# A change to a kernel

A Trainium2 kernel in Tile. Each change is traced through the code before it is run; then its result is given, and at the end why.

## The inputs

The reference program's inputs, by name, type and shape:

~~~text
x: float32 [3125, 256]
src: int32 [103125]
dst: int32 [103125]
edge_type_500: int32 [103125]
L0_gnn_mask_embed: float32 [256]
L0_gnn_Wl: float32 [3, 256, 256]
L0_gnn_Wr: float32 [3, 256, 256]
L0_gnn_b: float32 [3, 256]
L0_gnn_gamma: float32 [3, 256]
L0_gnn_beta: float32 [3, 256]
L0_gnn_rmean: float32 [3, 256]
L0_gnn_rvar: float32 [3, 256]
L0_ffn_gate_w: float32 [256, 16]
L0_ffn_gate_b: float32 [16]
L0_ffn_w1: float32 [16, 256, 512]
L0_ffn_b1: float32 [16, 512]
L0_ffn_w2: float32 [16, 512, 256]
L0_ffn_b2: float32 [16, 256]
L0_ffn_gamma: float32 [256]
L0_ffn_beta: float32 [256]
L1_gnn_relation_emb: float32 [500, 256]
L1_gnn_msg_w: float32 [4, 64, 64]
L1_gnn_msg_b: float32 [4, 64]
L1_gnn_upd_w: float32 [4, 64, 64]
L1_gnn_upd_b: float32 [4, 64]
L1_gnn_gate_w: float32 [1, 256]
L1_gnn_gate_b: float32 [1]
L1_ffn_Wr: float32 [256, 8]
L1_ffn_br: float32 [8]
L1_ffn_ln_g: float32 [8, 256]
L1_ffn_ln_b: float32 [8, 256]
L1_ffn_W1: float32 [8, 256, 1024]
L1_ffn_b1: float32 [8, 1024]
L1_ffn_W2: float32 [8, 1024, 256]
L1_ffn_b2: float32 [8, 256]
~~~

## The kernel

This version passes the check below. Parts that the changes do not touch are left out, as marked.

~~~python
import math
from contextlib import ExitStack
from itertools import islice
import concourse.bass as bass
import concourse.tile as tile
from concourse import mybir
from concourse._compat import with_exitstack
F32 = mybir.dt.float32
BF = mybir.dt.bfloat16
F16 = mybir.dt.float16
I32 = mybir.dt.int32
U32 = mybir.dt.uint32
AF = mybir.ActivationFunctionType
ALU = mybir.AluOpType
AX = mybir.AxisListType
PSUM = bass.MemoryType.PSUM
DRAM = bass.MemoryType.DRAM
P = 128
N = 3125
NB = 25
NP = NB * P
E = 103125
ET = 806
D = 256
KD = D // P
NREL = 500
EPS = 1e-5
TOP = 2
WT = 48
NS = 2 * NB + 2
def edge_windows():
    windows = []
    for b in range(NB):
# ... lines 34 to 42 left out
    return windows
def slot_tiles(b, sh):
    first = 2 * sh + 2 * (sh > b)
    return range(first, first + (4 if sh == b else 2))
def bcast(ap, n):
    return bass.AP(tensor=ap.tensor, offset=ap.offset, ap=[[0, P], [1, n]])
@with_exitstack
def gnn_moe_kernel(
    ctx: ExitStack,
    tc: tile.TileContext,
# ... lines 53 to 58 left out
):
# ... lines 60 to 62 left out
    const = ctx.enter_context(tc.tile_pool(name="const", bufs=1))
    dram = ctx.enter_context(tc.tile_pool(name="dram", bufs=1, space=DRAM))
    iota_n = const.tile([P, P], F32, name="iota_n")
    nc.gpsimd.iota(iota_n, pattern=[[1, P]], base=0, channel_multiplier=0,
                   allow_small_or_imprecise_dtypes=True)
    iota_p = const.tile([P, 1], F32, name="iota_p")
    nc.gpsimd.iota(iota_p, pattern=[[0, 1]], base=0, channel_multiplier=1,
                   allow_small_or_imprecise_dtypes=True)
    ident = const.tile([P, P], F32, name="ident")
    nc.vector.tensor_scalar(ident, iota_n, iota_p, None, op0=ALU.is_equal)
    before = const.tile([P, P], BF, name="before")
    nc.vector.tensor_scalar(before, iota_n, iota_p, None, op0=ALU.is_gt)
    ones = const.tile([P, P], BF, name="ones")
    nc.vector.memset(ones, 1.0)
    eps = const.tile([P, 1], F32, name="eps")
    nc.vector.memset(eps, EPS)
    xs = const.tile([P, NB, D], F32, name="xs")
    def layernorm(pool, src_of, dst_of, name):
        mv = pool.tile([P, NB, 2], F32, name=f"{name}_mv")
        for b in range(NB):
            st = pool.tile([P, 6], F32, name=f"{name}_st", bufs=4)
            nc.vector.bn_stats(st, src_of(b))
            nc.vector.bn_aggr(mv[:, b, :], st)
        sd = pool.tile([P, NB], F32, name=f"{name}_sd")
        nc.scalar.activation(sd, mv[:, :, 1], AF.Sqrt, bias=eps)
        rstd = pool.tile([P, NB], F32, name=f"{name}_rstd")
        nc.vector.reciprocal(rstd, sd)
        for b in range(NB):
            nc.vector.tensor_scalar(dst_of(b), src_of(b), mv[:, b, 0:1], rstd[:, b:b + 1],
                                    op0=ALU.subtract, op1=ALU.mult)
    def transpose(dst, rows, psum, name, step=1):
        pt = psum.tile([P, KD, P], F32, name=name)
        for k in range(KD):
            cols = rows[:, k * P:(k + 1) * P] if step == 1 else rows[:, k:D:KD]
            nc.tensor.transpose(pt[:, k, :], cols, ident)
        if dst is not None:
            nc.scalar.activation(dst, pt, AF.Copy)
        return pt
    graph = ctx.enter_context(ExitStack())
    edges = graph.enter_context(tc.tile_pool(name="edges", bufs=1))
    src_i = edges.tile([P, ET], I32, name="src_i")
    nc.sync.dma_start(src_i, src)
    dst_i = edges.tile([P, ET], I32, name="dst_i")
    nc.scalar.dma_start(dst_i, dst)
    et_i = edges.tile([P, ET], I32, name="et_i")
    nc.scalar.dma_start(et_i, etype)
    inv_dst = edges.tile([P, NB], F32, name="inv_dst")
    rs_dst = edges.tile([P, NB], F32, name="rs_dst")
    rs_src = edges.tile([P, NB], F32, name="rs_src")
    loops = edges.tile([1, 1], I32, name="loops")
    n_slow = None
    def split(pool, ids, hi, lo, add=0.0):
        for of, op, by, more in ((hi, ALU.logical_shift_right, 7, 0.0),
                                 (lo, ALU.bitwise_and, 127, add)):
            part = pool.tile([P, ET], I32, name="part", bufs=2)
            nc.vector.tensor_scalar(part, ids, by, None, op0=op)
            nc.vector.tensor_scalar(of, part, more, None, op0=ALU.add)
    def rsqrt_degree(pool, rs, deg):
        root = pool.tile([P, NB], F32, name="root", bufs=2)
        nc.scalar.activation(root, deg, AF.Sqrt)
        nc.vector.reciprocal(rs, root)
    def one_hot(pool, column, b, name="oh", bufs=8):
        oh = pool.tile([P, P], F32, name=name, bufs=bufs)
        nc.vector.tensor_scalar(oh, iota_n, column, float(-b * P), op0=ALU.subtract,
                                op1=ALU.is_equal)
        return oh
    def sum_all(width, fetch, column_of, scale, acc, work, psum, count):
        with tc.For_i(0, count, 1) as i:
            def column(a, dtype):
                c = work.tile([P, 1], dtype, name=f"far_column{dtype}", bufs=4)
                nc.vector.tensor_copy(c, a[:, bass.ds(i, 1)])
                return c
            rows = fetch(column)
            d = column(column_of, F32)
            for b in range(NB):
                oh = one_hot(work, d, b)
                ps = psum.tile([P, width], F32, name="ps", bufs=3)
                nc.tensor.matmul(ps, oh, rows, start=True, stop=True)
                if scale is None:
                    nc.vector.tensor_add(acc[:, b, :], ps, acc[:, b, :])
                else:
                    nc.vector.scalar_tensor_tensor(acc[:, b, :], ps, scale[:, b:b + 1],
                                                   acc[:, b, :], op0=ALU.mult, op1=ALU.add)
    def far_ends(pool, dst_f):
        hi_d = pool.tile([P, ET], F32, name="hi_d", bufs=1)
        part = pool.tile([P, ET], I32, name="part", bufs=1)
        nc.vector.tensor_scalar(part, dst_i, 7, None, op0=ALU.logical_shift_right)
        nc.vector.tensor_copy(hi_d, part)
        far = pool.tile([P, ET], F32, name="far", bufs=1)
        first_b = pool.tile([P, ET], F32, name="first_b", bufs=1)
        last_b = pool.tile([P, ET], F32, name="last_b", bufs=1)
        t = 0
        while t < ET:
            same = t
            while same < ET and buckets_of[same] == buckets_of[t]:
                same += 1
            nc.gpsimd.memset(first_b[:, t:same], float(buckets_of[t][0]))
            nc.gpsimd.memset(last_b[:, t:same], float(buckets_of[t][-1]))
            t = same
        nc.vector.tensor_tensor(first_b, hi_d, first_b, op=ALU.is_lt)
# ... lines 163 to 166 left out
        nc.vector.tensor_scalar(far, far, -1.0, None, op0=ALU.add)
        return far
    def sum_by_dst(width, fetch, scale, acc, dst_f, work, psum, finish):
        nc.vector.memset(acc, 0.0)
# ... lines 171 to 174 left out
        for t in range(ET):
            rows = fetch(lambda a, dtype: a[:, t:t + 1], t)
            for b in buckets_of[t]:
                lo, hi = windows[b]
                if t == lo:
                    sums[b] = psum.tile([P, width], F32, name="ps", bufs=3)
                oh = one_hot(work, dst_f[:, t:t + 1], b)
                nc.tensor.matmul(sums[b], oh, rows, start=t == lo, stop=t == hi - 1)
            for b in buckets_of[t]:
                if t == windows[b][1] - 1:
                    finish(b, sums.pop(b))
    def gather(pool, table, width, ids, name, bufs):
        rows = pool.tile([P, width], F32, name=name, bufs=bufs)
        nc.gpsimd.indirect_dma_start(out=rows, out_offset=None, in_=table,
                                     in_offset=bass.IndirectOffsetOnAxis(ap=ids, axis=0))
        return rows
    W = D + 1
    RG = 2
    assert ET % RG == 0
    r_rows = dram.tile([NREL, W], F32, name="r_rows")
    r_seq = [dram.tile([P, RG * W], F32, name=f"r_seq{i}") for i in range(ET // RG)]
    with tc.tile_pool(name="rel_pre", bufs=1) as pre:
        gw_sb = pre.tile([P, D], F32, name="gate_w")
        nc.sync.dma_start(gw_sb, bcast(g1_gw, D))
        gb_sb = pre.tile([P, 1], F32, name="gate_b")
        nc.sync.dma_start(gb_sb, bcast(g1_gb, 1))
        NR = NREL // 4
        rel = pre.tile([NR, 4, W], F32, name="rel")
        nc.sync.dma_start(rel[:, :, :D], g1_rel.rearrange("(g p) d -> p g d", p=NR))
        for g in range(4):
            prod = pre.tile([NR, 4, 64], F32, name="prod", bufs=2)
            dot = pre.tile([NR, 1], F32, name="dot", bufs=2)
# ... lines 207 to 213 left out
    next_r = iter(range(ET // RG))
    def fetch_relations(stage, n):
        for i in islice(next_r, n):
            rows = stage.tile([P, RG, W], F32, name="rel_rows")
            for j in range(RG):
                t = i * RG + j
                nc.gpsimd.indirect_dma_start(
                    out=rows[:, j, :], out_offset=None, in_=r_rows,
                    in_offset=bass.IndirectOffsetOnAxis(ap=et_i[:, t:t + 1], axis=0))
            nc.sync.dma_start(r_seq[i], rows.rearrange("p r w -> p (r w)"))
    cells = dram.tile([NB, P, NB * P], BF, name="cells")
    h = xs
    with ExitStack() as block:
        keep = block.enter_context(tc.tile_pool(name="g0_keep", bufs=1))
        ww = keep.tile([P, 3, KD, 2 * D], F32, name="ww")
        shift = keep.tile([P, 3 * D], F32, name="shift")
        raw_dst = keep.tile([P, NB], F32, name="raw_dst")
        fast = block.enter_context(ExitStack())
        rows_p = fast.enter_context(tc.tile_pool(name="g0_rows", bufs=1))
        part_hi = rows_p.tile([P, NB, 2, D], BF, name="part_hi")
        part_lo = rows_p.tile([P, NB, D + 2], BF, name="part_lo")
        own = rows_p.tile([P, NB, D], F32, name="own")
        work = fast.enter_context(tc.tile_pool(name="g0_work", bufs=2))
        def spread(b, layer, psum):
            hT = work.tile([P, KD, P], F32, name="hT")
            transpose(hT, h[:, b, :], psum, "pt")
            g = psum.tile([P, 2 * D], F32, name="g")
            for k in range(KD):
                nc.tensor.matmul(g, hT[:, k, :], ww[:, layer, k, :], start=k == 0,
                                 stop=k == KD - 1)
            nc.scalar.activation(part_hi[:, b, 0, :], g[:, :D], AF.Copy)
            rest = work.tile([P, D], F32, name="rest")
            nc.vector.tensor_sub(rest, g[:, :D], part_hi[:, b, 0, :])
            nc.scalar.activation(part_hi[:, b, 1, :], rest, AF.Copy)
            nc.vector.tensor_sub(part_lo[:, b, :D], rest, part_hi[:, b, 1, :])
            nc.vector.tensor_add(own[:, b, :], g[:, D:], shift[:, layer * D:(layer + 1) * D])
        def sums_of(b, cell, layer, psum):
            width = D + 1 if layer == 0 else D
            z = psum.tile([P, D + 1], F32, name="z")
            for sh in range(NB):
                nc.tensor.matmul(z[:, :width], cell[:, sh, :], part_lo[:, sh, :width],
                                 start=sh == 0, stop=False)
                for i in range(2):
                    nc.tensor.matmul(z[:, :D], cell[:, sh, :], part_hi[:, sh, i, :],
                                     start=False, stop=sh == NB - 1 and i == 1)
            return z
        def finish(b, z, layer):
            if layer == 0:
                nc.vector.tensor_copy(raw_dst[:, b:b + 1], z[:, D:])
                deg = work.tile([P, 1], F32, name="deg")
                nc.vector.tensor_scalar(deg, z[:, D:], 1.0, None, op0=ALU.max)
                nc.vector.reciprocal(inv_dst[:, b:b + 1], deg)
            zt = work.tile([P, D], F32, name="zt")
            nc.vector.scalar_tensor_tensor(zt, z[:, :D], inv_dst[:, b:b + 1], own[:, b, :],
                                           op0=ALU.mult, op1=ALU.add)
            if layer < 2:
                nc.vector.scalar_tensor_tensor(h[:, b, :], zt, 0.0, h[:, b, :],
                                               op0=ALU.max, op1=ALU.add)
            else:
                xt = work.tile([P, D], F32, name="xt")
                nc.scalar.dma_start(xt, x[b * P:(b + 1) * P, :])
                nc.vector.tensor_add(zt, zt, h[:, b, :])
                nc.vector.tensor_add(xs[:, b, :], xt, zt)
        with ExitStack() as first:
            one = first.enter_context(tc.tile_pool(name="g0_one", bufs=1))
            edge = first.enter_context(tc.tile_pool(name="g0_edge", bufs=1))
            key = edge.tile([P, ET], F16, name="key")
            s1 = edge.tile([P, ET], BF, name="s1")
            d1 = edge.tile([P, ET], BF, name="d1")
            at = edge.tile([P, ET], F16, name="at")
            cap = edge.tile([P, ET], F16, name="cap")
            with ExitStack() as prep:
                pre = prep.enter_context(tc.tile_pool(name="g0_pre", bufs=1))
                psum = prep.enter_context(tc.tile_pool(name="g0_preps", bufs=2, space=PSUM))
# ... lines 288 to 294 left out
                for name, ap in (("b", g0_b), ("gamma", g0_gamma), ("beta", g0_beta),
                                 ("rmean", g0_rmean), ("rvar", g0_rvar)):
                    bn[name] = pre.tile([P, 3 * D], F32, name=f"bn_{name}")
                    nc.scalar.dma_start(bn[name], bcast(ap, 3 * D))
                hi_s = pre.tile([P, ET], F16, name="hi_s")
                hi_d = pre.tile([P, ET], F16, name="hi_d")
# ... lines 301 to 309 left out
                gain = pre.tile([P, 3 * D], F32, name="gain")
# ... lines 311 to 315 left out
                for half in range(2):
                    for k in range(KD):
                        w = ww[:, :, k, half * D:(half + 1) * D]
                        nc.vector.tensor_mul(w, w, gain.rearrange("p (l n) -> p l n", l=3))
                layernorm(pre, lambda b: h[:, b, :], lambda b: h[:, b, :], "ln1")
                nc.sync.dma_start(h[0:1, 0, :], bass.AP(tensor=g0_mask.tensor,
                                                        offset=g0_mask.offset,
                                                        ap=[[D, 1], [1, D]]))
                nc.gpsimd.memset(part_lo[:, :, D:], 1.0)
                for b in range(NB):
                    spread(b, 0, psum)
            WC = WT // 3
            iota_cell = one.tile([P, NB, WT], F16, name="iota_cell")
            nc.gpsimd.iota(iota_cell, pattern=[[1, NB], [0, WT]], base=0, channel_multiplier=0,
                           allow_small_or_imprecise_dtypes=True)
            iota_tile = one.tile([P, NS, 2], F16, name="iota_tile")
            nc.gpsimd.iota(iota_tile, pattern=[[1, NS], [0, 2]], base=0, channel_multiplier=0,
                           allow_small_or_imprecise_dtypes=True)
            iota_0 = one.tile([P, P, 2], F16, name="iota_0")
            nc.gpsimd.iota(iota_0, pattern=[[1, P], [0, 2]], base=0, channel_multiplier=0,
                           allow_small_or_imprecise_dtypes=True)
            iota_1 = one.tile([P, P, 2], F16, name="iota_1")
            nc.gpsimd.iota(iota_1, pattern=[[1, P], [0, 2]], base=1, channel_multiplier=0,
                           allow_small_or_imprecise_dtypes=True)
            ident_bf = one.tile([P, P], BF, name="ident_bf")
            nc.vector.tensor_copy(ident_bf, ident)
            WS = WT + 2
            go_on = one.tile([P, NB, WS], F16, name="go_on")
            nc.gpsimd.memset(go_on, 1.0)
            nc.gpsimd.memset(go_on[:, :, :2], 0.0)
            member = [one.tile([P, NB, WS], F16, name=f"member{i}") for i in range(2)]
            for m in member:
                nc.gpsimd.memset(m[:, :, :2], 0.0)
            steps = first.enter_context(tc.tile_pool(name="g0_steps", bufs=2))
            psum = first.enter_context(tc.tile_pool(name="g0_ps1", bufs=1, space=PSUM))
            def two(ids):
                return ids.rearrange("p (a two) -> p a two", two=2)[:, :, None, :]
            def pairs(ids, n, table, name, room):
                oh = steps.tile([P, room // 2, P, 2], BF, name=name)
                nc.vector.tensor_tensor(
                    oh[:, :n // 2, :, :],
                    two(ids).to_broadcast([P, n // 2, P, 2]),
                    table[:, None, :, :].to_broadcast([P, n // 2, P, 2]), op=ALU.is_equal)
                return oh
            def rank(b):
                lo, hi = windows[b]
                m = member[b % 2]
                kb = steps.tile([P, WT], F16, name="kb")
                nc.vector.tensor_scalar(kb, key[:, lo:hi], float(-32 * b), None, op0=ALU.add)
                nc.vector.tensor_tensor(m[:, :, 2:], kb[:, None, :].to_broadcast([P, NB, WT]),
                                        iota_cell, op=ALU.is_equal)
                prior = psum.tile([P, NB, 4], F32, name="prior")
                for t in range(0, WT, 4):
                    nc.tensor.matmul(prior, before, m[:, :, 2 + t:6 + t], start=t == 0,
                                     stop=t == WT - 4)
                with nc.allow_low_precision(reason="counts, exact to 2048, more than any cell has"):
                    nc.vector.tensor_reduce(m[:, :, 1], prior, AX.X, ALU.add)
                upto = steps.tile([P, NB, WS], F16, name="upto", bufs=1)
                nc.vector.tensor_tensor_scan(
                    upto.rearrange("p a t -> p (a t)"), go_on.rearrange("p a t -> p (a t)"),
                    m.rearrange("p a t -> p (a t)"), 0.0, op0=ALU.mult, op1=ALU.add)
                nc.vector.tensor_mul(upto[:, :, 2:], upto[:, :, 2:], m[:, :, 2:])
                place = psum.tile([P, WT], F32, name="place")
                for sh in range(NB):
                    nc.tensor.matmul(place, ident_bf, upto[:, sh, 2:], start=sh == 0,
                                     stop=sh == NB - 1)
                ri = steps.tile([P, WT], I32, name="ri")
                nc.vector.tensor_scalar(ri, place, -1.0, None, op0=ALU.add)
                qi = steps.tile([P, WT], I32, name="qi")
                nc.vector.tensor_scalar(qi, ri, 7, 63, op0=ALU.logical_shift_right,
                                        op1=ALU.bitwise_and)
                slot = steps.tile([P, WT], F16, name="slot")
                nc.vector.scalar_tensor_tensor(slot, qi, -128.0, ri, op0=ALU.mult, op1=ALU.add)
                over = steps.tile([P, WT], F16, name="over")
                nc.vector.tensor_tensor(over, qi, cap[:, lo:hi], op=ALU.is_ge)
                to = steps.tile([P, WT], F16, name="to")
                nc.vector.scalar_tensor_tensor(to, over, 64.0, at[:, lo:hi], op0=ALU.mult,
                                               op1=ALU.add)
                nc.vector.tensor_add(to, to, qi)
                return slot, to
            def permute(b, slot, to):
                lo, _ = windows[b]
                ends = psum.tile([P, 2, NS], F32, name="ends")
                for t0 in range(0, WT, WC):
                    of = slice(t0, t0 + WC)
                    all_of = [P, WC // 2, NS, 2]
                    hit = steps.tile(all_of, BF, name="hit")
                    nc.vector.tensor_tensor(
                        hit, two(to[:, of]).to_broadcast(all_of),
                        iota_tile[:, None, :, :].to_broadcast(all_of), op=ALU.is_equal)
                    put = steps.tile([P, WC // 2, 2, NS, 2], BF, name="put")
                    for i, ids in enumerate((s1, d1)):
                        nc.vector.tensor_tensor(
                            put[:, :, i, :, :], hit,
                            two(ids[:, lo + t0:lo + t0 + WC]).to_broadcast(all_of), op=ALU.mult)
                    oh = pairs(slot[:, of], WC, iota_0, "oh_slot", WC)
                    for t in range(WC):
# ... lines 413 to 415 left out
                held = steps.tile([P, 2, NS], F16, name="held")
                nc.scalar.activation(held, ends, AF.Copy)
                return held
            def build(b, held):
                cell = steps.tile([P, NB, P], BF, name="cell", bufs=2)
                for group in (range(0, 8), range(8, 16), range(16, NB)):
                    tiles = [t for sh in group for t in slot_tiles(b, sh)]
                    oh = [pairs(held[:, i, tiles[0]:tiles[-1] + 1], len(tiles), iota_1,
                                f"oh_end{i}", 20) for i in range(2)]
                    for sh0 in range(group[0], group[-1] + 1, 4):
                        n = min(4, NB - sh0)
                        ps = psum.tile([P, 4, P], F32, name="block", bufs=2)
                        for sh in range(sh0, sh0 + n):
                            at_sh = slot_tiles(b, sh)
                            for t in at_sh:
                                u = t - tiles[0]
                                s_oh, d_oh = (o[:, u // 2, :, u % 2] for o in oh)
                                nc.tensor.matmul(ps[:, sh - sh0, :], s_oh, d_oh,
                                                 start=t == at_sh[0], stop=t == at_sh[-1])
                        nc.scalar.activation(cell[:, sh0:sh0 + n, :], ps[:, :n, :], AF.Copy)
                nc.scalar.dma_start(cells[b], cell.rearrange("p a q -> p (a q)"))
                return cell
            stage = first.enter_context(tc.tile_pool(name="rel_stage", bufs=4))
            fetch_relations(stage, 12)
            ranked, moved, built = {}, {}, {}
            for i in range(NB + 3):
                fetch_relations(stage, 5)
                if i < NB:
                    ranked[i] = rank(i)
                if 0 <= i - 1 < NB:
                    moved[i - 1] = permute(i - 1, *ranked.pop(i - 1))
                if 0 <= i - 2 < NB:
                    built[i - 2] = build(i - 2, moved.pop(i - 2))
                if 0 <= i - 3 < NB:
                    z = sums_of(i - 3, built.pop(i - 3), 0, psum)
                    finish(i - 3, z, 0)
        with ExitStack() as later:
            load = later.enter_context(tc.tile_pool(name="g0_load", bufs=4))
            stage = later.enter_context(tc.tile_pool(name="rel_stage2", bufs=8))
            psum = later.enter_context(tc.tile_pool(name="g0_ps2", bufs=2, space=PSUM))
            one = later.enter_context(tc.tile_pool(name="g0_deg", bufs=1))
            deg = one.tile([P, NB], F32, name="deg_dst")
            nc.vector.tensor_scalar(deg, raw_dst, 1.0, None, op0=ALU.max)
            rsqrt_degree(one, rs_dst, deg)
            row = one.tile([P, 1], F32, name="row")
            nc.vector.tensor_reduce(row, raw_dst, AX.X, ALU.add)
            ones_f = one.tile([P, 1], F32, name="ones_f")
            nc.vector.memset(ones_f, 1.0)
            some = psum.tile([1, 1], F32, name="some", bufs=1)
            nc.tensor.matmul(some, row, ones_f, start=True, stop=True)
            nc.vector.tensor_scalar(loops, some, float(ET * P), None, op0=ALU.not_equal)
            deg = one.tile([P, NB], F32, name="deg_src")
            nc.vector.memset(deg, 0.0)
            for layer in (1, 2):
                for b in range(NB):
                    spread(b, layer, psum)
                for b in range(NB):
                    cell = load.tile([P, NB, P], BF, name="cell2")
                    nc.scalar.dma_start(cell.rearrange("p a q -> p (a q)"), cells[b])
                    fetch_relations(stage, 4)
                    z = sums_of(b, cell, layer, psum)
                    if layer == 1:
                        d = work.tile([P, NB], F32, name="some_src")
                        nc.vector.tensor_reduce(d, cell, AX.X, ALU.add)
                        nc.vector.tensor_add(deg, deg, d)
                    finish(b, z, layer)
            nc.vector.tensor_scalar(deg, deg, 1.0, None, op0=ALU.max)
# ... lines 483 to 485 left out
        with ExitStack() as slow:
            one = slow.enter_context(tc.tile_pool(name="g0_slow", bufs=1))
            work = slow.enter_context(tc.tile_pool(name="g0_slow_work", bufs=3))
            psum = slow.enter_context(tc.tile_pool(name="g0_slow_ps", bufs=2, space=PSUM))
            dst_f = one.tile([P, ET], F32, name="dst_f0")
            table = dram.tile([NP, D], F32, name="h_rows")
            table_v = table.rearrange("(b p) d -> p b d", p=P)
            acc = one.tile([P, NB, D], F32, name="acc")
            deg = one.tile([P, 2, NB], F32, name="degs")
            with tc.For_i(0, n_slow, 1):
                nc.sync.dma_start(h, x.rearrange("(b p) d -> p b d", p=P))
                layernorm(one, lambda b: h[:, b, :], lambda b: h[:, b, :], "ln1b")
                nc.sync.dma_start(h[0:1, 0, :], bass.AP(tensor=g0_mask.tensor,
                                                        offset=g0_mask.offset,
# ... lines 500 to 502 left out
                for name, ids in (("d", dst_i), ("s", src_i)):
                    ends.append([one.tile([P, ET], F32, name=f"{part}_{name}")
# ... lines 505 to 507 left out
                with tc.For_i(0, ET, 1) as i:
                    for e in range(2):
                        oh = []
                        for part, n in zip(ends[e], (NB, P)):
                            c = work.tile([P, 1], F32, name="end_column", bufs=4)
                            nc.vector.tensor_copy(c, part[:, bass.ds(i, 1)])
                            oh.append(work.tile([P, n], F32, name=f"oh_{n}"))
                            nc.vector.tensor_scalar(oh[-1], iota_n[:, :n], c, None,
                                                    op0=ALU.is_equal)
                        ps = psum.tile([P, NB], F32, name="ps_deg")
# ... lines 518 to 523 left out
                for layer in range(3):
                    nc.sync.dma_start(table_v, h)
                    nc.vector.memset(acc, 0.0)
                    sum_all(D, lambda column: gather(work, table, D, column(src_i, I32), "rows", 3),
                            dst_f, None, acc, work, psum, ET)
                    for b in range(NB):
                        mean = work.tile([P, D], F32, name="mean")
                        nc.vector.tensor_scalar(mean, acc[:, b, :], inv_dst[:, b:b + 1], None,
                                                op0=ALU.mult)
                        z = psum.tile([P, D], F32, name="ps", bufs=3)
                        for half, rows in enumerate((mean, h[:, b, :])):
                            rT = work.tile([P, KD, P], F32, name="rT")
                            transpose(rT, rows, psum, "pt")
                            for k in range(KD):
                                nc.tensor.matmul(z, rT[:, k, :],
                                                 ww[:, layer, k, half * D:(half + 1) * D],
                                                 start=half == k == 0, stop=half == k == 1)
                        zt = work.tile([P, D], F32, name="zt")
# ... lines 542 to 548 left out
    TS = 2 * P
    def moe(tag, n_exp, hidden, gw, gb, w1, b1, w2, b2, act, ln, rows_of, x_rows, total,
# ... lines 551 to 554 left out
        with ExitStack() as block:
            keep = block.enter_context(tc.tile_pool(name=f"{tag}_keep", bufs=1))
            tok_g = keep.tile([P, nq], I32, name="tok_g")
            tok_s = keep.tile([P, nq], I32, name="tok_s")
            wt_q = keep.tile([P, nq], F32, name="wt_q")
            exp_i = keep.tile([1, nt], I32, name="exp_i")
            oh = keep.tile([3 * 32, nt], BF, name="oh")
            b2_sb = keep.tile([3 * 32, D], BF, name="b2_sb")
            b1_t = keep.tile([P, nj, nt], F32, name="b1_t")
            if ln is not None:
                ln_t = keep.tile([P, 2, KD, nt], F32, name="ln_t")
            with ExitStack() as route:
                one = route.enter_context(tc.tile_pool(name=f"{tag}_one", bufs=1))
                work = route.enter_context(tc.tile_pool(name=f"{tag}_rwork", bufs=3))
                psum = route.enter_context(tc.tile_pool(name=f"{tag}_rps", bufs=2, space=PSUM))
                gw_sb = one.tile([P, KD, n_exp], F32, name="gw_sb")
                nc.sync.dma_start(gw_sb, gw.rearrange("(k p) e -> p k e", p=P))
                gb_sb = one.tile([P, n_exp], F32, name="gb_sb")
                nc.sync.dma_start(gb_sb, bcast(gb, n_exp))
                b1_sb = one.tile([n_exp, hidden], F32, name="b1_sb")
                nc.sync.dma_start(b1_sb, b1)
                if ln is not None:
                    ln_sb = one.tile([n_exp, 2, D], F32, name="ln_sb")
                    for i in range(2):
                        nc.sync.dma_start(ln_sb[:, i, :], ln[i])
                b2_f = one.tile([3 * 32, D], F32, name="b2_f")
                b2_p = one.tile([3 * 32, D], BF, name="b2_p")
# ... lines 582 to 590 left out
                logits = one.tile([P, NB, n_exp], F32, name="logits")
                top_v = one.tile([P, NB, 8], F32, name="top_v")
                top_i = one.tile([P, NB, 8], U32, name="top_i")
                for b in range(NB):
                    rT = work.tile([P, KD, P], F32, name="rT")
                    transpose(rT, rows_of(b), psum, "pt")
                    pl = psum.tile([P, n_exp], F32, name="pl")
# ... lines 598 to 603 left out
                wt = one.tile([P, TOP, NB], F32, name="wt")
                gap = one.tile([P, NB], F32, name="gap")
# ... lines 606 to 608 left out
                top_f = one.tile([P, NB, TOP], F32, name="top_f")
                nc.vector.tensor_copy(top_f, top_i[:, :, :TOP])
                chose = [one.tile([P, NB, n_exp], F32, name=f"chose{c}") for c in range(TOP)]
# ... lines 612 to 615 left out
                either = one.tile([P, NB, n_exp], BF, name="either")
                nc.vector.tensor_add(either, chose[0], chose[1])
                rank = psum.tile([P, NB, n_exp], F32, name="rank", bufs=1)
                nc.tensor.matmul(rank, before, either, start=True, stop=True)
                n_of = psum.tile([P, NB, n_exp], F32, name="n_of", bufs=1)
                nc.tensor.matmul(n_of, ones, either, start=True, stop=True)
                pos = one.tile([P, NB + 1, n_exp], F32, name="pos")
# ... lines 623 to 625 left out
                tiles_i = one.tile([P, n_exp], I32, name="tiles_i")
                nc.vector.tensor_scalar(tiles_i, pos[:, NB, :], float(TS - 1), None, op0=ALU.add)
                nc.vector.tensor_scalar(tiles_i, tiles_i, 8, None, op0=ALU.logical_shift_right)
                tiles = one.tile([P, n_exp], F32, name="tiles")
                nc.vector.tensor_copy(tiles, tiles_i)
                end = one.tile([P, n_exp], F32, name="end")
# ... lines 632 to 634 left out
                start = one.tile([P, n_exp], F32, name="start")
                nc.vector.tensor_sub(start, end, tiles)
                nc.vector.tensor_scalar(start, start, float(TS), None, op0=ALU.mult)
                at = one.tile([P, NB, n_exp], F32, name="at")
# ... lines 639 to 641 left out
                slot_f = one.tile([P, TOP, NB], F32, name="slot_f")
# ... lines 643 to 645 left out
                slot_i = one.tile([P, TOP, NB], I32, name="slot_i")
                nc.vector.tensor_copy(slot_i, slot_f)
                part = one.tile([P, TOP, NB], I32, name="part")
                slot_hi = one.tile([P, TOP, NB], F32, name="slot_hi")
                slot_lo = one.tile([P, TOP, NB], F32, name="slot_lo")
# ... lines 651 to 654 left out
                token = one.tile([P, NB], F32, name="token")
                nc.gpsimd.iota(token, pattern=[[P, NB]], base=1, channel_multiplier=1,
                               allow_small_or_imprecise_dtypes=True)
                pq = psum.tile([P, 2, nq], F32, name="pq", bufs=1)
                for c in range(TOP):
                    all_of = [P, NB, nq]
                    hit = one.tile(all_of, F32, name="hit")
# ... lines 662 to 664 left out
                    put = one.tile([P, NB, 2, nq], F32, name="put")
# ... lines 666 to 669 left out
                    for b in range(NB):
                        lo = work.tile([P, P], F32, name="oh_lo")
# ... lines 672 to 676 left out
                none = one.tile([P, nq], F32, name="none")
                spare = one.tile([P, nt, TS // P], F32, name="spare")
# ... lines 679 to 686 left out
                done = one.tile([P, nt, n_exp], F32, name="done")
# ... lines 688 to 690 left out
                exp_t = one.tile([P, nt], F32, name="exp_t")
# ... lines 692 to 694 left out
                row_i = one.tile([3 * 32, 1], I32, name="row_i")
                nc.vector.tensor_copy(row_i, iota_p[:3 * 32, :])
                nc.vector.tensor_scalar(row_i, row_i, 31, None, op0=ALU.bitwise_and)
                row = one.tile([3 * 32, 1], F32, name="row")
                nc.vector.tensor_copy(row, row_i)
                nc.vector.tensor_scalar(oh, exp_t[:3 * 32, :], row, None, op0=ALU.is_equal)
                oh_f = one.tile([n_exp, nt], F32, name="oh_f")
                nc.vector.tensor_copy(oh_f, oh[:n_exp, :])
                for j in range(nj):
                    pb = psum.tile([P, nt], F32, name="pl")
                    nc.tensor.matmul(pb, b1_sb[:, j * P:(j + 1) * P], oh_f, start=True, stop=True)
                    nc.scalar.activation(b1_t[:, j, :], pb, AF.Copy)
                if ln is not None:
                    for i in range(2):
                        for k in range(KD):
                            pb = psum.tile([P, nt], F32, name="pl")
                            nc.tensor.matmul(pb, ln_sb[:, i, k:D:KD], oh_f, start=True, stop=True)
                            nc.scalar.activation(ln_t[:, i, k, :], pb, AF.Copy)
            with ExitStack() as run:
                wpool = run.enter_context(tc.tile_pool(name=f"{tag}_w", bufs=3))
                work = run.enter_context(tc.tile_pool(name=f"{tag}_work", bufs=3))
                psum = run.enter_context(tc.tile_pool(name=f"{tag}_ps", bufs=2, space=PSUM))
                for t in range(nt):
                    beside(t)
                    e = nc.sync.value_load(exp_i[0:1, t:t + 1], min_val=0, max_val=n_exp - 1)
                    w1_t = wpool.tile([P, 1, KD, hidden], F32, name="w1_t")
                    nc.sync.dma_start(w1_t, w1[bass.ds(e, 1), :, :].rearrange(
                        "e (p k) f -> p e k f", k=KD))
                    w2_t = wpool.tile([P, 1, nj, D], F32, name="w2_t")
                    nc.sync.dma_start(w2_t, w2[bass.ds(e, 1), :, :].rearrange(
                        "e (j p) d -> p e j d", p=P))
                    pt = psum.tile([P, KD, TS], F32, name="pt")
# ... lines 727 to 732 left out
                    xT = work.tile([P, KD, TS], F32, name="xT")
                    for k in range(KD):
                        if ln is None:
                            nc.vector.tensor_copy(xT[:, k, :], pt[:, k, :])
                        else:
                            nc.vector.tensor_scalar(xT[:, k, :], pt[:, k, :],
                                                    ln_t[:, 0, k, t:t + 1], ln_t[:, 1, k, t:t + 1],
                                                    op0=ALU.mult, op1=ALU.add)
                    hid = work.tile([P, nj, TS], F32, name="hid")
                    for j0 in range(0, nj, 2):
                        ph = psum.tile([P, 2, TS], F32, name="ph", bufs=3)
# ... lines 744 to 748 left out
                        for j in range(j0, j0 + 2):
                            if act == AF.Relu and j % 2:
                                nc.vector.tensor_scalar(hid[:, j, :], ph[:, j - j0, :],
                                                        b1_t[:, j, t:t + 1], 0.0,
                                                        op0=ALU.add, op1=ALU.max)
                            else:
                                nc.scalar.activation(hid[:, j, :], ph[:, j - j0, :], act,
                                                     bias=b1_t[:, j, t:t + 1])
                    for half in range(TS // P):
                        q = t * (TS // P) + half
                        of = slice(half * P, (half + 1) * P)
                        py = psum.tile([P, D], F32, name="py")
# ... lines 761 to 765 left out
                        y = work.tile([P, D], F32, name="y", bufs=4)
                        nc.vector.tensor_scalar(y, py, wt_q[:, q:q + 1], None, op0=ALU.mult)
                        st = nc.gpsimd.indirect_dma_start(
                            out=total, in_=y, in_offset=None,
                            out_offset=bass.IndirectOffsetOnAxis(ap=tok_s[:, q:q + 1], axis=0),
                            compute_op=ALU.add)
                        if half:
                            tc.declare_no_dep(st.ins, group=f"{tag}_add{t}", reason="other rows")
                        tc.add_to_no_dep_group(f"{tag}_add{t}", st.ins)
    def bucket_rows(table, b, n=1):
        return table[b * P:(b + n) * P, :].rearrange("(b p) d -> p b d", p=P)
    with ExitStack() as block:
        keep = block.enter_context(tc.tile_pool(name="f0_tokens", bufs=1))
        xl = keep.tile([P, NB, D], F32, name="xl")
        gamma = keep.tile([P, D], F32, name="gamma")
        nc.scalar.dma_start(gamma, bcast(f0_gamma, D))
        beta = keep.tile([P, D], F32, name="beta")
        nc.scalar.dma_start(beta, bcast(f0_beta, D))
        x_rows = dram.tile([NP, D], F32, name="f0_x")
        total = dram.tile([NP + TS, D], F32, name="f0_total")
        stage = block.enter_context(tc.tile_pool(name="rel_stage3", bufs=8))
        with tc.tile_pool(name="f0_ln", bufs=1) as pre:
            layernorm(pre, lambda b: xs[:, b, :], lambda b: xl[:, b, :], "ln2")
            for b in range(0, NB, 5):
                for table in (x_rows, total):
                    nc.sync.dma_start(bucket_rows(table, b, 5), xl[:, b:b + 5, :])
            nc.sync.dma_start(bucket_rows(total, NB, 2), xl[:, :2, :])
        fetch_relations(stage, 40)
        moe("f0", 16, 512, f0_gw, f0_gb, f0_w1, f0_b1, f0_w2, f0_b2, AF.Relu, None,
            lambda b: xl[:, b, :], x_rows, total, lambda t: fetch_relations(stage, 1))
        assert next(next_r, None) is None
        with tc.tile_pool(name="f0_end", bufs=1) as post:
            for b in range(0, NB, 5):
                nc.sync.dma_start(xl[:, b:b + 5, :], bucket_rows(total, b, 5))
            layernorm(post, lambda b: xl[:, b, :], lambda b: xl[:, b, :], "ln3")
            for b in range(NB):
                nc.vector.tensor_mul(xl[:, b, :], xl[:, b, :], gamma)
                nc.vector.tensor_add(xs[:, b, :], xs[:, b, :], beta)
                nc.vector.tensor_add(xs[:, b, :], xs[:, b, :], xl[:, b, :])
    h_rows = dram.tile([NP, W], F32, name="hc_rows")
    with ExitStack() as block:
        keep = block.enter_context(tc.tile_pool(name="g1_keep", bufs=1))
        h = keep.tile([P, NB, D], F32, name="hc")
        acc = keep.tile([P, NB, W], F32, name="accc")
        dst_f = keep.tile([P, ET], F32, name="dst_f")
        nc.vector.tensor_copy(dst_f, dst_i)
        km = keep.tile([P, KD, D], F32, name="km")
        ku = keep.tile([P, KD, D], F32, name="ku")
        mb = keep.tile([P, D], F32, name="mb")
        nc.sync.dma_start(mb, bcast(g1_mb, D))
        ub = keep.tile([P, D], F32, name="ub")
        nc.sync.dma_start(ub, bcast(g1_ub, D))
        with ExitStack() as prep:
            pre = prep.enter_context(tc.tile_pool(name="g1_pre", bufs=1))
# ... lines 820 to 823 left out
            for kern, w, name in ((km, g1_mwt, "mw"), (ku, g1_uwt, "uw")):
                w_sb = pre.tile([P, 4, 64], F32, name=name)
# ... lines 826 to 828 left out
                for bo in range(4):
                    for bi in range(4):
                        i, sign = blades[bo][bi]
                        k, half = divmod(bi, 2)
                        rows = slice(half * 64, (half + 1) * 64)
                        nc.vector.tensor_scalar(kern[rows, k, bo * 64:(bo + 1) * 64],
                                                w_sb[rows, i, :], float(sign), None, op0=ALU.mult)
            layernorm(pre, lambda b: xs[:, b, :], lambda b: h[:, b, :], "ln4")
            for b in range(NB):
                hs = pre.tile([P, W], F32, name="hs", bufs=4)
# ... lines 839 to 842 left out
        with ExitStack() as run:
            work = run.enter_context(tc.tile_pool(name="g1_work", bufs=3))
            psum = run.enter_context(tc.tile_pool(name="g1_ps", bufs=2, space=PSUM))
            RC = 3
            held = {}
            def fetch(column, t=None):
                hg = gather(work, h_rows, W, column(src_i, I32), "hg", 16)
                if t is None:
                    rg = gather(work, r_rows, W, column(et_i, I32), "rg", 2)
                else:
                    if t % (RC * RG) == 0:
                        held[0] = work.tile([P, RC, RG, W], F32, name="rg_seq")
                        for i in range(min(RC, (ET - t) // RG)):
                            nc.sync.dma_start(held[0][:, i, :, :].rearrange("p r w -> p (r w)"),
                                              r_seq[t // RG + i])
                    rg = held[0][:, t // RG % RC, t % RG, :]
                nc.vector.tensor_mul(hg, hg, rg)
                return hg
            def finish(b, ps):
                g = work.tile([P, W], F32, name="g")
                nc.vector.scalar_tensor_tensor(g, ps, rs_dst[:, b:b + 1], acc[:, b, :],
                                               op0=ALU.mult, op1=ALU.add)
                gT = work.tile([P, KD, P], F32, name="gT")
                transpose(gT, g, psum, "pt")
                pa = psum.tile([P, D], F32, name="pa")
                for k in range(KD):
                    nc.tensor.matmul(pa, gT[:, k, :], km[:, k, :], start=k == 0, stop=k == KD - 1)
                u = work.tile([P, D], F32, name="u")
                nc.vector.scalar_tensor_tensor(u, mb, g[:, D:W], h[:, b, :],
                                               op0=ALU.mult, op1=ALU.add)
                nc.vector.tensor_add(u, pa, u)
                uT = work.tile([P, KD, P], F32, name="uT")
                transpose(uT, u, psum, "pt")
                po = psum.tile([P, D], F32, name="pa")
                for k in range(KD):
                    nc.tensor.matmul(po, uT[:, k, :], ku[:, k, :], start=k == 0, stop=k == KD - 1)
                o = work.tile([P, D], F32, name="o")
                nc.vector.tensor_add(o, po, ub)
                x_v = xs[:, b, :].rearrange("p (c k) -> p k c", k=4)
                nc.vector.tensor_add(x_v, x_v, o.rearrange("p (k c) -> p k c", k=4))
            sum_by_dst(W, fetch, rs_dst, acc, dst_f, work, psum, finish)
    graph.close()
    with ExitStack() as block:
        keep = block.enter_context(tc.tile_pool(name="f1_tokens", bufs=1))
        xl = keep.tile([P, NB, D], F32, name="xl2")
        xn = keep.tile([P, NB, D], F32, name="xn")
        x_rows = dram.tile([NP, D], F32, name="f1_x")
        total = dram.tile([NP + TS, D], F32, name="f1_total")
        with tc.tile_pool(name="f1_ln", bufs=1) as pre:
            for b in range(0, NB, 5):
                nc.sync.dma_start(bucket_rows(total, b, 5), xs[:, b:b + 5, :])
            nc.sync.dma_start(bucket_rows(total, NB, 2), xs[:, :2, :])
            layernorm(pre, lambda b: xs[:, b, :], lambda b: xl[:, b, :], "ln5")
            layernorm(pre, lambda b: xl[:, b, :], lambda b: xn[:, b, :], "ln6")
            for b in range(0, NB, 5):
                nc.sync.dma_start(bucket_rows(x_rows, b, 5), xn[:, b:b + 5, :])
        moe("f1", 8, 1024, f1_wr, f1_br, f1_w1, f1_b1, f1_w2, f1_b2, AF.Gelu, (f1_lng, f1_lnb),
            lambda b: xl[:, b, :], x_rows, total)
        nc.sync.dma_start(out, total[:N, :])
_INS = [
    "x", "src", "dst", "edge_type_500",
# ... lines 904 to 911 left out
]
def _laid_out(name, a):
    import numpy as np
    a = np.asarray(a)
    if name == "x":
        a = np.concatenate([a, np.zeros((NP - N, D), a.dtype)])
    elif name in ("src", "dst", "edge_type_500"):
        fill = 0 if name == "edge_type_500" else NP - 1
        a = np.concatenate([a, np.full(ET * P - E, fill, a.dtype)]).reshape(ET, P).T
    elif name in ("L1_gnn_msg_w", "L1_gnn_upd_w"):
        a = a.transpose(0, 2, 1)
    return np.ascontiguousarray(a)
def kernel(**inputs):
# ... lines 925 to 928 left out
    for name in _INS:
        a = _laid_out(name, inputs[name])
        arrays[f"in_{name}_dram"] = a
        args.append(nc.dram_tensor(f"in_{name}_dram", a.shape, mybir.dt.from_np(a.dtype),
                                   kind="ExternalInput").ap())
    args.append(nc.dram_tensor("out_0_dram", (N, D), F32, kind="ExternalOutput").ap())
# ... lines 935 to 939 left out
~~~

## The check

Each version is built for the chip and then run in the instruction-level simulator with its race detector on. The run must end, and the outputs must be finite and agree with the reference within bounds. A version can fail by a data race, a semaphore race, a deadlock, NaN or inf, wrong values, a read of memory that it has not written, or a refusal by the build. The simulator fills memory that was never written with NaN and refuses most reads of bytes that still belong to an earlier tile. Tile gives a tile its slot at its first write; tiles of one tag take their slots in the order in which the code first writes them, while other ready work may be reordered; a deadlock over slots is found when the kernel is built.

## Change 1, to the kernel above

~~~diff
--- before.py
+++ after.py
@@ -189,10 +189,10 @@
                                      in_offset=bass.IndirectOffsetOnAxis(ap=ids, axis=0))
         return rows
     W = D + 1
-    RG = 2
-    assert ET % RG == 0
+    RG = 4
+    of_group = [range(t, min(t + RG, ET)) for t in range(0, ET, RG)]
     r_rows = dram.tile([NREL, W], F32, name="r_rows")
-    r_seq = [dram.tile([P, RG * W], F32, name=f"r_seq{i}") for i in range(ET // RG)]
+    r_seq = [dram.tile([P, len(g) * W], F32, name=f"r_seq{i}") for i, g in enumerate(of_group)]
     with tc.tile_pool(name="rel_pre", bufs=1) as pre:
         gw_sb = pre.tile([P, D], F32, name="gate_w")
         nc.sync.dma_start(gw_sb, bcast(g1_gw, D))
@@ -211,16 +211,24 @@
             nc.vector.tensor_scalar(rel[:, g, :D], rel[:, g, :D], rel[:, g, D:W], None,
                                     op0=ALU.mult)
         nc.sync.dma_start(r_rows.rearrange("(g p) d -> p g d", p=NR), rel)
-    next_r = iter(range(ET // RG))
+    next_r = iter(range(len(of_group)))
+    landing = []
     def fetch_relations(stage, n):
         for i in islice(next_r, n):
+            g = of_group[i]
             rows = stage.tile([P, RG, W], F32, name="rel_rows")
-            for j in range(RG):
-                t = i * RG + j
+            for j, t in enumerate(g):
                 nc.gpsimd.indirect_dma_start(
                     out=rows[:, j, :], out_offset=None, in_=r_rows,
                     in_offset=bass.IndirectOffsetOnAxis(ap=et_i[:, t:t + 1], axis=0))
-            nc.sync.dma_start(r_seq[i], rows.rearrange("p r w -> p (r w)"))
+            store_relations()
+            landing.append((i, rows))
+    def store_relations():
+        if not landing:
+            return
+        i, rows = landing.pop()
+        n = len(of_group[i])
+        nc.gpsimd.dma_start(r_seq[i], rows[:, :n, :].rearrange("p r w -> p (r w)"))
     cells = dram.tile([NB, P, NB * P], BF, name="cells")
     h = xs
     with ExitStack() as block:
@@ -399,7 +407,7 @@
                 for t0 in range(0, WT, WC):
                     of = slice(t0, t0 + WC)
                     all_of = [P, WC // 2, NS, 2]
-                    hit = steps.tile(all_of, BF, name="hit")
+                    hit = steps.tile(all_of, BF, name="hit", bufs=1)
                     nc.vector.tensor_tensor(
                         hit, two(to[:, of]).to_broadcast(all_of),
                         iota_tile[:, None, :, :].to_broadcast(all_of), op=ALU.is_equal)
@@ -433,13 +441,12 @@
                                 nc.tensor.matmul(ps[:, sh - sh0, :], s_oh, d_oh,
                                                  start=t == at_sh[0], stop=t == at_sh[-1])
                         nc.scalar.activation(cell[:, sh0:sh0 + n, :], ps[:, :n, :], AF.Copy)
-                nc.scalar.dma_start(cells[b], cell.rearrange("p a q -> p (a q)"))
+                nc.sync.dma_start(cells[b], cell.rearrange("p a q -> p (a q)"))
                 return cell
-            stage = first.enter_context(tc.tile_pool(name="rel_stage", bufs=4))
-            fetch_relations(stage, 12)
+            stage = first.enter_context(tc.tile_pool(name="rel_stage", bufs=3))
             ranked, moved, built = {}, {}, {}
             for i in range(NB + 3):
-                fetch_relations(stage, 5)
+                fetch_relations(stage, 4 if i % 2 else 3)
                 if i < NB:
                     ranked[i] = rank(i)
                 if 0 <= i - 1 < NB:
@@ -449,9 +456,10 @@
                 if 0 <= i - 3 < NB:
                     z = sums_of(i - 3, built.pop(i - 3), 0, psum)
                     finish(i - 3, z, 0)
+            store_relations()
         with ExitStack() as later:
             load = later.enter_context(tc.tile_pool(name="g0_load", bufs=4))
-            stage = later.enter_context(tc.tile_pool(name="rel_stage2", bufs=8))
+            stage = later.enter_context(tc.tile_pool(name="rel_stage2", bufs=4))
             psum = later.enter_context(tc.tile_pool(name="g0_ps2", bufs=2, space=PSUM))
             one = later.enter_context(tc.tile_pool(name="g0_deg", bufs=1))
             deg = one.tile([P, NB], F32, name="deg_dst")
@@ -471,14 +479,15 @@
                     spread(b, layer, psum)
                 for b in range(NB):
                     cell = load.tile([P, NB, P], BF, name="cell2")
-                    nc.scalar.dma_start(cell.rearrange("p a q -> p (a q)"), cells[b])
-                    fetch_relations(stage, 4)
+                    nc.sync.dma_start(cell.rearrange("p a q -> p (a q)"), cells[b])
+                    fetch_relations(stage, 2 if b % 4 == 3 else 1)
                     z = sums_of(b, cell, layer, psum)
                     if layer == 1:
                         d = work.tile([P, NB], F32, name="some_src")
                         nc.vector.tensor_reduce(d, cell, AX.X, ALU.add)
                         nc.vector.tensor_add(deg, deg, d)
                     finish(b, z, layer)
+            store_relations()
             nc.vector.tensor_scalar(deg, deg, 1.0, None, op0=ALU.max)
             rsqrt_degree(one, rs_src, deg)
         fast.close()
@@ -783,17 +792,19 @@
         nc.scalar.dma_start(beta, bcast(f0_beta, D))
         x_rows = dram.tile([NP, D], F32, name="f0_x")
         total = dram.tile([NP + TS, D], F32, name="f0_total")
-        stage = block.enter_context(tc.tile_pool(name="rel_stage3", bufs=8))
+        stage = block.enter_context(tc.tile_pool(name="rel_stage3", bufs=4))
         with tc.tile_pool(name="f0_ln", bufs=1) as pre:
             layernorm(pre, lambda b: xs[:, b, :], lambda b: xl[:, b, :], "ln2")
             for b in range(0, NB, 5):
                 for table in (x_rows, total):
                     nc.sync.dma_start(bucket_rows(table, b, 5), xl[:, b:b + 5, :])
             nc.sync.dma_start(bucket_rows(total, NB, 2), xl[:, :2, :])
-        fetch_relations(stage, 40)
+        fetch_relations(stage, 20)
         moe("f0", 16, 512, f0_gw, f0_gb, f0_w1, f0_b1, f0_w2, f0_b2, AF.Relu, None,
-            lambda b: xl[:, b, :], x_rows, total, lambda t: fetch_relations(stage, 1))
-        assert next(next_r, None) is None
+            lambda b: xl[:, b, :], x_rows, total,
+            lambda t: fetch_relations(stage, 1 if t % 2 else 0))
+        fetch_relations(stage, len(of_group))
+        store_relations()
         with tc.tile_pool(name="f0_end", bufs=1) as post:
             for b in range(0, NB, 5):
                 nc.sync.dma_start(xl[:, b:b + 5, :], bucket_rows(total, b, 5))
@@ -843,7 +854,7 @@
         with ExitStack() as run:
             work = run.enter_context(tc.tile_pool(name="g1_work", bufs=3))
             psum = run.enter_context(tc.tile_pool(name="g1_ps", bufs=2, space=PSUM))
-            RC = 3
+            RC = 2
             held = {}
             def fetch(column, t=None):
                 hg = gather(work, h_rows, W, column(src_i, I32), "hg", 16)
@@ -852,9 +863,11 @@
                 else:
                     if t % (RC * RG) == 0:
                         held[0] = work.tile([P, RC, RG, W], F32, name="rg_seq")
-                        for i in range(min(RC, (ET - t) // RG)):
-                            nc.sync.dma_start(held[0][:, i, :, :].rearrange("p r w -> p (r w)"),
-                                              r_seq[t // RG + i])
+                        first_g = t // RG
+                        for i, g in enumerate(of_group[first_g:first_g + RC]):
+                            nc.sync.dma_start(
+                                held[0][:, i, :len(g), :].rearrange("p r w -> p (r w)"),
+                                r_seq[first_g + i])
                     rg = held[0][:, t // RG % RC, t % RG, :]
                 nc.vector.tensor_mul(hg, hg, rg)
                 return hg
~~~

### Trace

1. The hunks, in the diff's order.
   - Relation setup: `RG` goes 2 to 4, `of_group` replaces the assert, and each `r_seq[i]` is sized `len(g) * W`.
   - `fetch_relations`: the gathers of group i go into a `rel_rows` tile, then `store_relations()` stores the earlier group, then `landing` takes this one. The store moves from sync to gpsimd.
   - `permute`: tag `hit` gets `bufs=1`.
   - `build`: the store of `cells[b]` moves from scalar to sync.
   - `rel_stage`: 4 to 3 bufs, the 12-group prefetch is gone, 3 or 4 groups a trip, a closing `store_relations()`.
   - `rel_stage2`: 8 to 4 bufs, the `cell2` load moves to sync, 1 or 2 groups a trip, a closing store.
   - `rel_stage3`: 8 to 4 bufs, 20 groups ahead, one per odd `t`, then the rest and a closing store; the assert goes.
   - `g1`: `RC` goes 3 to 2, and the `rg_seq` loads follow `of_group`.

2. Groups. `range(0, 806, 4)` starts at 0, 4, ..., 804, so there are 202 groups. Group 0 is 0..3, group 100 is 400..403, and group 201 is 804..805 with length 2. `r_seq[201]` is [128, 514] and the others [128, 1028]. The last store reads `rows[:, :2, :]`, which gives 2*257 = 514 columns: shapes agree. Columns 2 and 3 of that tile are never written. Are they read? `:n` with n = 2 leaves them out, so no NaN leaves the tile.

3. Does each group get stored exactly once, from its own tile? Trip 0 of the first loop has n = 3. Group 0 gathers, `landing` is empty and returns, then (0, rows0) goes in. Group 1 gathers, (0, rows0) is popped and stored, and (1, rows1) goes in. Group 2 stores 1. `landing` never holds more than one entry, so `pop()` cannot take the wrong end. A middle trip carries one entry over and continues the same way.

4. Count over the phases. 28 trips of 3 and 4 alternating give 14*7 = 98. A later layer has b = 3, 7, 11, 15, 19, 23 with 2 groups, hence 25+6 = 31, twice 62: total 160. Then 20 more make 180. `beside(t)` adds one per odd `t`; nt stands on left-out lines, but `fetch_relations(stage, len(of_group))` drains `next_r` whatever nt is. Should the iterator run out earlier, `islice` simply yields nothing. All 202 are gathered, and the last `store_relations()` writes the final one before `g1`.

5. Does a tile outlive its pool? Group 97 is in `landing` at the end of the loop, and `store_relations()` stands inside `with ExitStack() as first`. The second stands inside `later`, the third inside the f0 block whose `stage` lives to the block's end. Each time `landing` is empty when the pool closes, so the next pool's first call returns at `if not landing`.

6. Can slots deadlock? With 3 bufs, group 3 needs the slot of group 0. Store 0 was written in code after the gathers of group 1, ahead of group 3's gathers. In general the slot of i waits for store i-3, which follows the gathers of i-2. Only one undisposed tile is held, so even two bufs would turn over. With 4 bufs there is more room, and the wait always points backwards in code.

7. Order of gather, store and reuse. The Trainium skill's DMA page warns that DMAs on one queue are not ordered by the queue; a dependent one needs the completion semaphore. All gathers and stores here are on gpsimd, so is queue order being relied on? Every access is to a Tile tile: the store reads `rows`, a read-after-write on the gathers, and the next gather in that slot is a write-after-release. Tile emits these waits itself. The store has F32 on both sides with no PSUM operand, which is legal on that queue.

8. Queue change of `cells`. `nc.sync.dma_start(cells[b], ...)` writes and a later sync load reads the same DRAM tile. The same engine gives no order, but `cells` is a DRAM tile whose write-then-read is tracked, and `cell` (2 bufs) is released only after its store and the matmuls of `sums_of`. In `later`, sync waits on `cell2` slots freed by matmuls and the reduce of four trips before; those need nothing queued behind them on sync.

9. `hit` with one slot. Per block of `t0`, `hit` is written by vector, read twice by vector into `put`, then rewritten at the next `t0`. All accesses shown are `nc.vector` in code order, and the later write depends only on earlier reads. The matmul lines there are left out; their operands are not guessed at. The slot frees itself unless they read `hit`, and even then they come earlier in code.

10. Space in the first phase, in bytes per partition rounded up to 32.
    - const: 512+32+512+256+256+32+25600 = 27200.
    - edges: 3*3232+3*128+32 = 10112.
    - g0_keep: 12288+3072+128 = 15488.
    - g0_rows: 25600+12928+25600 = 64128.
    - g0_work: four tags 8192, deg 64, some_src 256 = 8512.
    - g0_one: 2400+224+512+512+256+2528+5056 = 11488.
    - g0_edge: 5*1632 = 8160.
    - g0_steps: six small tags 1536, upto 2528, oh_slot 8192, oh_end 20480, hit 1664, put 6656, held 448, cell 12800 = 54304.
    - rel_stage: 4112 rounds to 4128, three times 12384.

    The sum is 211776. The Trainium skill's SBUF page leaves about 208 KiB, 212992, on trn2. It fits by 1216 bytes; a second `hit` slot would have brought 213440, which explains `bufs=1`.

11. The other pools. `rel_stage2` and `rel_stage3` go from 8*2080 = 16640 to 4*4128 = 16512, a shrink. `rg_seq` goes from 3*6168 to 3*8224, about 6 KiB more in `g1`, where const, edges, keep and the printed work tags come near 160 KiB; with the five `far_ends` columns added it stays well under.

12. Reads in `fetch`. `t % 8 == 0` allocates. t = 0 loads groups 0 and 1; t = 5 reads slot 5//4%2 = 1, column 1, edge tile 5. t = 400 has `first_g` = 100. At t = 800, `of_group[200:202]` loads group 200 with 4 and group 201 with `:2`. t = 805 reads slot 201%2 = 1, column 1, written. Columns 2 and 3 of that slot would be t = 806 and 807, which the loop never reaches.

13. Weighing. No step ended in a fault. The riskiest new access is the deferred gpsimd store of the group carried in `landing` over a pool's end, closed by the `store_relations()` inside each block; next comes the thin margin of step 10. The forecast is a pass, the remaining doubt being space and left-out lines.

Verdict before the run: it passes the check (chance of passing: 86 in 100).

### Result

The version passed the check. It also gave the right result on a Trainium2 chip.

## Why change 1 passed

A near version was refused by the build:

~~~text
ValueError: Not enough space for pool "rel_stage" with 12.09375 kb per partition, max_allocated=0 in MemoryType.SB. There was 9.03125 kb per partition left
  Pool allocated at kernel.py:438
  line 938, in kernel: gnn_moe_kernel(tc, *args)
~~~

From that version to this one:

~~~diff
--- before.py
+++ after.py
@@ -213,4 +213,5 @@
         nc.sync.dma_start(r_rows.rearrange("(g p) d -> p g d", p=NR), rel)
     next_r = iter(range(len(of_group)))
+    landing = []
     def fetch_relations(stage, n):
         for i in islice(next_r, n):
@@ -221,5 +222,12 @@
                     out=rows[:, j, :], out_offset=None, in_=r_rows,
                     in_offset=bass.IndirectOffsetOnAxis(ap=et_i[:, t:t + 1], axis=0))
-            nc.gpsimd.dma_start(r_seq[i], rows[:, :len(g), :].rearrange("p r w -> p (r w)"))
+            store_relations()
+            landing.append((i, rows))
+    def store_relations():
+        if not landing:
+            return
+        i, rows = landing.pop()
+        n = len(of_group[i])
+        nc.gpsimd.dma_start(r_seq[i], rows[:, :n, :].rearrange("p r w -> p (r w)"))
     cells = dram.tile([NB, P, NB * P], BF, name="cells")
     h = xs
@@ -371,5 +379,5 @@
                 with nc.allow_low_precision(reason="counts, exact to 2048, more than any cell has"):
                     nc.vector.tensor_reduce(m[:, :, 1], prior, AX.X, ALU.add)
-                upto = steps.tile([P, NB, WS], F16, name="upto")
+                upto = steps.tile([P, NB, WS], F16, name="upto", bufs=1)
                 nc.vector.tensor_tensor_scan(
                     upto.rearrange("p a t -> p (a t)"), go_on.rearrange("p a t -> p (a t)"),
@@ -400,5 +408,5 @@
                     of = slice(t0, t0 + WC)
                     all_of = [P, WC // 2, NS, 2]
-                    hit = steps.tile(all_of, BF, name="hit")
+                    hit = steps.tile(all_of, BF, name="hit", bufs=1)
                     nc.vector.tensor_tensor(
                         hit, two(to[:, of]).to_broadcast(all_of),
@@ -449,4 +457,5 @@
                     z = sums_of(i - 3, built.pop(i - 3), 0, psum)
                     finish(i - 3, z, 0)
+            store_relations()
         with ExitStack() as later:
             load = later.enter_context(tc.tile_pool(name="g0_load", bufs=4))
@@ -479,4 +488,5 @@
                         nc.vector.tensor_add(deg, deg, d)
                     finish(b, z, layer)
+            store_relations()
             nc.vector.tensor_scalar(deg, deg, 1.0, None, op0=ALU.max)
             rsqrt_degree(one, rs_src, deg)
@@ -795,4 +805,5 @@
             lambda t: fetch_relations(stage, 1 if t % 2 else 0))
         fetch_relations(stage, len(of_group))
+        store_relations()
         with tc.tile_pool(name="f0_end", bufs=1) as post:
             for b in range(0, NB, 5):
~~~

The easiest place to break is SBUF space in the first phase. `rel_stage` now needs 3 slots of `[P, RG, W]` F32 with `RG = 4`: 4·257·4 = 4112 bytes, padded to 4128, so 12384. That is the message's 12.09375 kb. The near version had 9.03125 kb, or 9248 bytes, left.

Two lines separate it from this one in space: `upto` and `hit`, each with `bufs=1`. A slot of `upto` is 25·50·2 = 2500 bytes, padded to 2528; one of `hit` is 8·52·2·2 = 1664. Freeing both gives 9248 + 4192 = 13440, which holds 12384 with 1056 over. Either alone is short: by 1472 with only `hit` freed, by 608 with only `upto`. The `upto` line already stood in the passing kernel; the change adds the `hit` line. The deciding rule is pool space, from the message and the code's shapes.

The rest holds by the code: `landing` holds at most one group, each `store_relations()` runs before its pool closes, and `rows[:, :n, :]` with `n` = 2 leaves unwritten columns out of the last store. The near version's immediate store from gpsimd was not run.

The trace in hindsight. The forecast was right. Step 10 decided it: space, with `hit` at one slot. Its false words are "It fits by 1216 bytes": the message gives 9248 + 2528 + 1664 − 12384 = 1056. Its terms add up to 211776, so the 160 bytes lie in the limit of about 208 KiB or in something unprinted. "A second `hit` slot would have brought 213440" still ends right: short by 608. The groups (98 + 62 + 20 = 180, drained to 202), the slot order of step 6 and the indices of step 12 recount correctly. Step 9 left the matmul lines of `permute` open, step 4 left `nt` open, and step 11 assumed the pool of `far_ends`; the pass settles all three for the check, and the chip run gave the right result.

To carry over. When a staging tile is enlarged in a phase that nearly fills SBUF, add every open pool in padded bytes and see which `bufs` cuts pay for the growth; leave a margin for bytes that the page's rounded limit does not show.
